# A change to a kernel

A Trainium2 kernel in raw Bass for eight cores. Each change is traced through the code before it is run; then its result is given, and at the end why.

## The inputs

From the reference program:

~~~python
kernel_name = 'mk_prb_d1_jaxref_4096_7b7665'
def setup_inputs(seed: int = 0):
    np.random.seed(seed)
    _w = jnp.asarray
    def _L0_attn_setup():
        import jax, jax.numpy as jnp
        import numpy as np
        K_FACTOR = 0.5
        key = jax.random.key(seed)
        k1, k2, k3, k4 = jax.random.split(key, 4)
        B, S, H, I = (1, 2048, 4096, 11008)
        x = jax.random.normal(k1, (B, S, H), dtype=jnp.float32)
        w_gate = jax.random.normal(k2, (I, H), dtype=jnp.float32) * 0.02
        w_up = jax.random.normal(k3, (I, H), dtype=jnp.float32) * 0.02
        w_down = jax.random.normal(k4, (H, I), dtype=jnp.float32) * 0.02
        return {'x': x, 'w_gate': w_gate, 'w_up': w_up, 'w_down': w_down}
    _L0_attn_in = _L0_attn_setup()
    def _L0_ffn_setup():
        import jax, jax.numpy as jnp
        import numpy as np
        SCALE = 16.0 / 8.0
        key = jax.random.key(seed)
        ks = jax.random.split(key, 6)
        B, S, IN, OUT, E, R = (4, 2048, 4096, 4096, 4, 8)
        x = jax.random.normal(ks[0], (B, S, IN), dtype=jnp.float32)
        W = jax.random.normal(ks[1], (OUT, IN), dtype=jnp.float32) * 0.02
        b = jax.random.normal(ks[2], (OUT,), dtype=jnp.float32) * 0.02
        A = jax.random.normal(ks[3], (E, R, IN), dtype=jnp.float32) * 0.02
        Bm = jax.random.normal(ks[4], (E, OUT, R), dtype=jnp.float32) * 0.02
        Wr = jax.random.normal(ks[5], (E, IN), dtype=jnp.float32) * 0.02
        return {'x': x, 'W': W, 'b': b, 'A': A, 'Bm': Bm, 'Wr': Wr}
    _L0_ffn_in = _L0_ffn_setup()
    _d = {
        "L0_attn_x": _L0_attn_in["x"],
        "L0_attn_w_gate": _L0_attn_in["w_gate"],
        "L0_attn_w_up": _L0_attn_in["w_up"],
        "L0_attn_w_down": _L0_attn_in["w_down"],
        "L0_ffn_W": _L0_ffn_in["W"],
        "L0_ffn_b": _L0_ffn_in["b"],
        "L0_ffn_A": _L0_ffn_in["A"],
        "L0_ffn_Bm": _L0_ffn_in["Bm"],
        "L0_ffn_Wr": _L0_ffn_in["Wr"],
    }
    _x0 = _d["L0_attn_x"]
    _d["L0_attn_x"] = jax.random.normal(jax.random.fold_in(jax.random.key(seed), 1), (2, 4096, 4096), dtype=_x0.dtype)
    del _x0
    return _d
~~~

## The kernel

This version passes the check below. Parts that the changes do not touch are left out, as marked.

~~~python
import numpy as np
import ml_dtypes
import concourse.bass as bass
import concourse.mybir as mybir
from contextlib import ExitStack
from concourse.bass_utils import run_bass_kernel_spmd
F32 = mybir.dt.float32
BF16 = mybir.dt.bfloat16
I16 = mybir.dt.int16
I32 = mybir.dt.int32
AF = mybir.ActivationFunctionType
ALU = mybir.AluOpType
# ... lines 13 to 15 left out
TCORE = 1024
H = 4096
II = 11008
NJ = 4
NTILE = 8
NCP = 43
NU = 2 * NCP
ORDER_GU = (4, 5, 1, 7, 2, 3, 6)
ORDER_OUT = (4, 5, 2, 3, 1, 7, 6)
APOS = {m: i for i, m in enumerate(ORDER_GU)}
# ... lines 26 to 31 stand in the diff
WK = 8
KBN = (11, 11, 11, 10)
KB0 = (0, 11, 22, 33)
NV = NOP * len(KBN)
# ... lines 36 to 81 left out
W_SLOT, W_LOADED = [], []
for first in ({B00: 0, B10: 1, S4: 2, B11: 3, B01: 4, "S3": 5}, {B00: 3, B10: 4, S4: 5, B11: 0, B01: 1, "S3": 2}):
# ... lines 84 to 86 left out
OUT_SLOT, OUT_LOADED = rotation({B10: 0, B00: 1, S4: 2, B11: 3, B01: 4, "S3": 5}, NV)
# ... lines 88 to 95 left out
def build_nc():
    nc = bass.Bass("TRN2", target_bir_lowering=False)
    xd = nc.dram_tensor("x", [TCORE, H], F32, kind="ExternalInput").ap()
# ... lines 99 to 107 left out
    with ExitStack() as ctx:
        BIG = ctx.enter_context(nc.sbuf_tensor("BIG", [128, 81920], BF16))
        OB = ctx.enter_context(nc.sbuf_tensor("OB", [128, 20480], BF16))
        IDENT = ctx.enter_context(nc.sbuf_tensor("IDENT", [128, 128], BF16))
        ONES = ctx.enter_context(nc.sbuf_tensor("ONES", [128, 128], BF16))
        CT = ctx.enter_context(nc.sbuf_tensor("CT", [128, 576], F32))
        QF = ctx.enter_context(nc.sbuf_tensor("QF", [128, TCORE], BF16))
        LNS = ctx.enter_context(nc.sbuf_tensor("LNS", [128, 120], F32))
        SC = ctx.enter_context(nc.sbuf_tensor("SC", [128, 512], F32))
        PSA = ctx.enter_context(nc.psum_tensor("PSA", [128, 4096], F32))
        XA = BIG[:, 0:57344].rearrange("p (m k t) -> p m k t", m=7, k=16)
        WB0 = 57344
# ... lines 120 to 122 left out
        def wslot(w, what):
            o = WB0 + 4096 * W_SLOT[w][what]
            return BIG[:, o:o + 4096]
        def oslot(v, what):
            o = D_SLOT[OUT_SLOT[v][what]]
            return BIG[:, o:o + 512 * KBN[v // NOP]]
        def aout(v, m):
            return BIG[:, D_A[m]:D_A[m] + 512 * KBN[v // NOP]].rearrange("p (k t) -> p k t", t=512)
        QD = BIG[:, 56320:56832]
        LS = BIG[:, 56832:57344]
        LB = [BIG[:, o:o + 1024].rearrange("p (n c) -> p n c", n=2) for o in (68608, 80896)]
        OF = OB[:].bitcast(F32)
        T1 = [OF[:, 512 * i:512 * i + 512] for i in range(2)]
        T2 = [OF[:, 1024 + 512 * i:1536 + 512 * i] for i in range(2)]
        T3 = [OF[:, 2048 + 512 * i:2560 + 512 * i] for i in range(2)]
        SS = [OB[:, 6144 + 2048 * i:8192 + 2048 * i].rearrange("p (q t) -> p q t", q=4) for i in range(2)]
        SSF = [OB[:, 6144 + 2048 * i:8192 + 2048 * i] for i in range(2)]
        CB = [OB[:, 10240 + 4096 * i:14336 + 4096 * i].rearrange("p (j w) -> p j w", j=NJ) for i in range(2)]
        JNKA = OB[:, 18432:19456]
        JNKD = OB[:, 19456:20480]
        PS = [OB[:, 10240 + 3584 * i:13824 + 3584 * i].rearrange("p (m t) -> p m t", m=7) for i in range(2)]
# ... lines 144 to 151 stand in the diff
               for i, q in enumerate(QUADRANTS)} for o in (2048, 1024)]
        D1 = [OF[:, 512 * j:512 * j + 512] for j in range(NJ)]
        D2 = [OF[:, 2048 + 512 * j:2560 + 512 * j] for j in range(NJ)]
        YR = [OF[:, 4096 + 2048 * i:6144 + 2048 * i].rearrange("p (j t) -> p j t", j=NJ) for i in range(3)]
        A36 = CT[:].bitcast(BF16).rearrange("p (h n) -> p h n", n=36)
# ... lines 157 to 161 left out
        QTB = SC[:, 288:416].bitcast(BF16).rearrange("p (j n) -> p j n", n=32)
# ... lines 163 to 169 left out
        BST = LNS[:, 0:48].rearrange("p (a b) -> p a b", b=6)
# ... lines 171 to 173 left out
        def bank(i):
            return PSA[:, 512 * (i % 8):512 * (i % 8) + 512]
        def bank16(i):
            return bank(i).bitcast(BF16)
        def gbank(i, k):
            return bank(5 * i + k)
        def wbank(w, grp, j):
            return bank(((0, 1), (2, 3))[(w + grp) % 2][j])
# ... lines 182 to 191 left out
        S = {n: ctx.enter_context(nc.semaphore(n)) for n in names}
        (s_id, s_a36, s_var, s_rstd, s_xn, s_xtr, s_xea, s_xed, s_lgt, s_xs, s_gsub,
# ... lines 194 to 197 left out
         s_do01, s_do00, s_do11, s_dt1, s_dw, s_eps, s_acc, s_wp, s_wa4, s_wd4, s_w5, s_wa2,
         s_wd2, s_wa3, s_wd3, s_w1, s_wa7, s_wd7, s_wa6, s_wd6, s_ws4, s_ws3, s_ws7,
         s_ws1, s_ws6, s_wde) = (S[n] for n in names)
        s_x = [ctx.enter_context(nc.semaphore(f"s_x{i}")) for i in range(4 + 2 * NTILE)]
# ... lines 202 to 206 left out
        s_wl = [[ctx.enter_context(nc.semaphore(f"s_wl{b}{i}")) for i in range(6)] for b in range(2)]
        s_ol = [ctx.enter_context(nc.semaphore(f"s_ol{i}")) for i in range(6)]
        s_wys = {q: ctx.enter_context(nc.semaphore(f"s_wys{q}")) for q in QUADRANTS}
        s_al = [ctx.enter_context(nc.semaphore(f"s_al{i}")) for i in range(7)]
        s_lb = [ctx.enter_context(nc.semaphore(f"s_lb{i}")) for i in range(2)]
        s_yl = [ctx.enter_context(nc.semaphore(f"s_yl{i}")) for i in range(3)]
# ... lines 213 to 229 stand in the diff
                n[i % 2] += 16 * 2 * (GROUPS[ITEMS[i][1]][1] - GROUPS[ITEMS[i][1]][0])
# ... lines 231 to 245 stand in the diff
            def load_unit(i):
                o = i - 2
                if i in (0, 1, NCP, NCP + 1):
                    w = NVW - 1 if i < 2 else NW - 1
                    first = i in (0, NCP)
                    e.wait_ge(s_wp, 14 * w + (2 if first else 12))
                    load_b(i, B10)
                    load_b(i, B00)
                    e.wait_ge(s_wp, 14 * w + (8 if first else 14))
                    load_b(i, B11)
                    load_b(i, B01)
                    return
                e.wait_ge(s_pr, 7 * o + 4)
                load_b(i, B10)
# ... lines 260 to 266 left out
            def load_wb(w, s):
                h, n = QUAD[s]
                b, v = divmod(w, NVW)
                o = wb_offset(v, h, n)
                e.dma_start(out=wslot(w, s), in_=wo[o:o + 128 * 512 * WK].rearrange("(p f) -> p f", p=128)
                            ).then_inc(s_wl[b][W_SLOT[w][s]], 16)
            def load_next_wb(w):
                e.wait_ge(s_wp, 14 * w + 2)
                load_wb(w + 1, B10)
                e.wait_ge(s_wp, 14 * w + 6)
                e.wait_ge(s_ws6, w + 1)
                load_wb(w + 1, B00)
                e.wait_ge(s_wp, 14 * w + 10)
                load_wb(w + 1, B11)
                e.wait_ge(s_wp, 14 * w + 12)
# ... lines 282 to 304 left out
            def load_a(kb, m):
                i = APOS[m]
# ... lines 307 to 311 left out
                            ).then_inc(s_lb[op % 2], 16)
            for q in range(4):
                e.dma_start(out=XB[0][:, 1024 * q:1024 * q + 1024], in_=xd[0:128, 1024 * q:1024 * q + 1024]
# ... lines 315 to 331 stand in the diff
            for i in range(2, NCP):
                load_unit(i)
                while k < len(ITEMS) and item_load_unit(k) <= i - 1:
# ... lines 335 to 338 left out
            load_wb(NVW, B10)
            load_wb(NVW, B00)
            e.wait_ge(s_pr, 7 * (NCP - 1) + 3)
            load_wb(NVW, B11)
            e.wait_ge(s_pr, 7 * (NCP - 1) + 5)
            e.wait_ge(s_sb, 2 * NCP)
            load_wb(NVW, B01)
            for w in range(NVW, NW - 1):
# ... lines 347 to 374 left out
            for v in range(NV):
                nxt = v + 1
                kb = v // NOP
                turn = v % NOP == NOP - 1 and nxt < NV
# ... lines 379 to 420 left out
        def _(e):
# ... lines 422 to 472 left out
            for c in range(NCP):
                e.wait_ge(s_ps, c + 1)
                kb, k = divmod(c, KBN[0])
# ... lines 476 to 487 left out
                y_store(s)
                if s + 3 < 4 * NV:
                    y_load(s + 3)
# ... lines 491 to 514 stand in the diff
                for j in range(8):
                    mm = e.transpose(bank16(7)[0:32, 128 * j:128 * j + 128], QTB[:, j, :], IDENT[:])
                mm.then_inc(s_qt, 1)
            def use_bank(i, k):
                if 5 * i + k >= 8:
                    pi, pk = divmod(5 * i + k - 8, 5)
                    e.wait_ge((s_fy, s_fz, s_fx, s_f7, s_f6)[pk], pi + 1)
            def product(i, m, k, start):
                src = gslot(i, GU_SLOT[m])
                for kk in range(16):
                    mm = e.matmul(gbank(i, k), src[:, 128 * kk:128 * kk + 128], XA[:, APOS[m], kk, :],
                                  start=(start and kk == 0), stop=(kk == 15), skip_group_check=not start)
                mm.then_inc(s_pr, 1)
            def unit(i):
                use_bank(i, 0)
                if i == 0:
                    e.wait_ge(s_wd7, NVW)
                e.wait_ge(s_sa, 3 * i + 1)
                product(i, 4, 0, True)
                use_bank(i, 1)
                if i == NCP + 1:
                    e.wait_ge(s_tho, 2)
# ... lines 537 to 549 stand in the diff
                use_bank(i, 3)
# ... lines 551 to 557 stand in the diff
                product(i, 2, 0, False)
                e.wait_ge(s_q, i + 1)
                e.wait_ge(s_sb, 2 * i + 1)
# ... lines 561 to 566 left out
            def w_product(w, p):
                b, v = divmod(w, NVW)
                pair, kb = divmod(w, 2)
                m = ORDER_OUT[p]
                grp = p % 2
                what = {4: S4, 5: B11, 2: B00, 3: "S3", 1: B11, 7: B10, 6: B01}[m]
                rhs = wslot(w, what)
                if m == 4:
                    e.wait_ge(s_ws4, w + 1)
                elif m == 5:
# ... lines 577 to 584 stand in the diff
                if w == NVW and m == 5:
# ... lines 586 to 591 stand in the diff
                    elif m == 5:
                        if w:
                            e.wait_ge(s_wa6 if kb else s_wd6, 2 * (pair + kb - 1) + j + 1)
                    elif m == 2:
                        e.wait_ge(s_wd4 if kb else s_wa4, 2 * pair + j + 1)
                    elif m == 3:
                        e.wait_ge(s_w5, 2 * w + j + 1)
                    elif m == 1:
                        e.wait_ge(s_wd2 if kb else s_wa2, 2 * pair + j + 1)
                    elif m == 7:
                        e.wait_ge(s_wd3 if kb else s_wa3, 2 * pair + j + 1)
                    else:
                        e.wait_ge(s_w1, 2 * w + j + 1)
                    c = 256 * b + 128 * j
                    for k in range(WK):
                        mm = e.matmul(wbank(w, grp, j), XA[:, APOS[m], WK * kb + k, c:c + 128],
                                      rhs[:, 512 * k:512 * k + 512], start=(k == 0 and m not in (2, 3)),
                                      stop=(k == WK - 1), skip_group_check=m in (2, 3))
                    mm.then_inc(s_wp, 1)
            def spread_thresholds():
                e.wait_ge(s_dg, 1)
                for c in range(8):
                    mm = e.matmul(bank(5 + c // 4)[:, 128 * (c % 4):128 * (c % 4) + 128], ONES[:],
# ... lines 615 to 629 stand in the diff
                a, b = aout(v, m), oslot(v, what)
                op = v % NOP
                extra = {2: (QF[:, 512:1024], LB[op % 2][:, 0, :]), 3: (QF[:, 0:512], LB[op % 2][:, 1, :]),
                         1: (QF[:, 0:512], LB[op % 2][:, 0, :]), 6: (QD, LS)}.get(m) if kb == LAST else None
                e.wait_ge(s_al[APOS[m]], 16 * (kb + 1))
                if extra:
                    e.wait_ge(s_ls, op + 1)
                for j in range(NJ):
# ... lines 638 to 640 left out
                    elif m == 5:
                        if v:
                            e.wait_ge(s_do11, 4 * (v - 1) + j + 1)
                    elif m == 2:
# ... lines 645 to 653 left out
                    for k in range(n):
                        mm = e.matmul(obank(v, grp, j), a[:, k, 128 * j:128 * j + 128], b[:, 512 * k:512 * k + 512],
                                      start=(start and k == 0),
                                      stop=(k == n - 1 and not extra), skip_group_check=not start)
                    if extra:
                        mm = e.matmul(obank(v, grp, j), extra[0][:, 128 * j:128 * j + 128], extra[1], start=False,
                                      stop=True, skip_group_check=not start)
                    mm.then_inc(s_dp, 1)
            def out_unit(v):
# ... lines 663 to 668 left out
                e.wait_ge(s_ol[OUT_SLOT[v][B11]], OUT_LOADED[v][B11])
# ... lines 670 to 674 left out
                out_product(v, 5, B11, 1, True)
                out_product(v, 2, B00, 0, False)
                e.wait_ge(s_s3, v + 1)
                out_product(v, 3, "S3", 1, False)
                e.wait_ge(s_s1, v + 1)
                out_product(v, 1, B11, 0, True)
                e.wait_ge(s_s7, v + 1)
                out_product(v, 7, B10, 1, True)
                e.wait_ge(s_s6, v + 1)
# ... lines 684 to 694 stand in the diff
                unit(i)
            for w in range(NVW, NW):
# ... lines 697 to 702 left out
        def _(e):
            def rstd(j):
# ... lines 705 to 707 left out
                e.activation(out=RSTD[:, j:j + 1], in_=LV[:, j:j + 1], func=AF.Exp, scale=-0.5)
                e.drain()
# ... lines 710 to 727 stand in the diff
                e.wait_ge(s_x[5 + 2 * t], 16)
                for q in range(4):
                    e.drain()
                    e.activation(out=JNKX, in_=XB[t][:, 1024 * q:1024 * q + 1024], func=AF.Copy,
                                 accum_out=ACC[:, q:q + 1])
                e.drain()
                e.activation(out=JNK4, in_=ACC, func=AF.Copy, scale=-1.0 / H, accum_out=NMEAN[:, t:t + 1])
            def squares_of(t):
                for q in range(4):
                    e.drain()
                    e.activation(out=JNKX, in_=XB[t][:, 1024 * q:1024 * q + 1024], func=AF.Square,
                                 bias=NMEAN[:, t:t + 1], accum_out=ACQ[:, q:q + 1])
                e.drain()
                e.activation(out=JNK4, in_=ACQ, func=AF.Copy, scale=1.0 / H, accum_out=VE[:, t:t + 1])
# ... lines 742 to 748 left out
            def bisect(it):
                e.wait_ge(s_bm, it + 1)
                for j in range(NBD, 8):
                    e.drain()
                    mm = e.activation(out=JNKA, in_=CB[j // 4][:, j % 4, :], func=AF.Sign, bias=NTM[:, j:j + 1],
                                      accum_out=C8[:, j:j + 1])
                mm.then_inc(s_ba, 1)
            def count(k, step):
# ... lines 757 to 762 left out
                for i in range(NTA * step, NTA * step + NTA):
# ... lines 764 to 766 left out
                    mm = e.activation(out=JNKA[:, 0:w], in_=CB[k % 2][:, j, 0:w], func=AF.Sign,
                                      bias=NEGT[:, c:c + 1], accum_out=CTA[:, c, g:g + 1])
                if step == 3:
                    mm.then_inc(s_ac, 1)
# ... lines 771 to 811 left out
            def out_unit(v):
# ... lines 813 to 819 left out
                for j in range(NJ):
                    e.wait_ge(s_dp, 28 * v + 8 + j + 1)
# ... lines 822 to 827 stand in the diff
                if kb:
                    if b:
                        for n in W_GAPS_ACT.get(v, ()):
# ... lines 831 to 837 stand in the diff
                    normalize(t, 2)
                    x_out(t, 1)
                    normalize(t, 3)
                    x_out(t, 2)
                    x_out(t, 3)
# ... lines 843 to 853 stand in the diff
                for p, q, sem in ((2, "10", s_wa2), (3, "01", s_wa3), (5, "00", s_wa7), (6, "11", s_wa6)):
                    for j in range(2):
                        e.wait_ge(s_wp, 14 * w + 2 * p + j + 1)
# ... lines 857 to 874 stand in the diff
                gate_unit(i)
            for w in range(NVW, NW):
# ... lines 877 to 883 left out
        def _(e):
            def stats(t):
                for k in range(8):
                    if t == 0 and k % 2 == 0:
# ... lines 888 to 894 stand in the diff
                e.drain()
# ... lines 896 to 925 stand in the diff
                e.drain()
                e.tensor_tensor(out=G4, in0=LG[:, :, 0:4], in1=GM.unsqueeze(2).broadcast_to([128, 8, 4]),
                                op=ALU.subtract).then_inc(s_gsub, 1)
            def mix():
# ... lines 930 to 938 left out
                for j in range(8):
                    mm = e.tensor_tensor(out=QTB[:, j, :].rearrange("p (e r) -> p e r", r=8),
                                         in0=LG[:, j, 4:36].rearrange("p (e r) -> p e r", r=8),
                                         in1=G4[:, j, :].unsqueeze(2).broadcast_to([128, 4, 8]), op=ALU.mult)
                mm.then_inc(s_qtb, 1)
# ... lines 944 to 1003 left out
            def count(k, step):
# ... lines 1005 to 1010 left out
                for i in range((NTH - NTA) * step, (NTH - NTA) * step + NTH - NTA):
# ... lines 1012 to 1014 left out
                    mm = e.tensor_scalar(out=JNKD[:, 0:w], in0=CB[k % 2][:, j, 0:w],
                                         scalar1=TH[:, NHALF + c:NHALF + c + 1], scalar2=None, op0=ALU.is_gt,
                                         op1=ALU.add, accum_out=CTD[:, c, g:g + 1])
                if step == 3:
                    mm.then_inc(s_dc, 1)
# ... lines 1020 to 1054 left out
            def diagonals():
                e.drain()
                for c in range(8):
                    mm = e.tensor_scalar(out=JNKD[:, 128 * c:128 * c + 128], in0=IDENT[:], scalar1=THR[:, c:c + 1],
                                         scalar2=None, op0=ALU.mult)
                mm.then_inc(s_dg, 1)
            def thresholds():
                e.wait_ge(s_thm, 1)
                for t in range(2):
                    e.tensor_copy(out=THB[:, 512 * t:512 * t + 512], in_=bank(5 + t)).then_inc(s_tho, 1)
            def ahead(i):
# ... lines 1066 to 1068 left out
                e.wait_ge(w[B10], n)
                e.wait_ge(w[B00], n)
                e.tensor_tensor(out=gslot(i, S4), in0=gslot(i, B10), in1=gslot(i, B00), op=ALU.subtract
                                ).then_inc(s_sa, 1)
                e.wait_ge(w[B11], n)
                e.tensor_tensor(out=gslot(i, S1), in0=gslot(i, B00), in1=gslot(i, B11), op=ALU.add).then_inc(s_sa, 1)
                e.tensor_tensor(out=gslot(i, B10), in0=gslot(i, B10), in1=gslot(i, B11), op=ALU.add).then_inc(s_sa, 1)
# ... lines 1076 to 1086 left out
            def products(i):
# ... lines 1088 to 1095 left out
                e.tensor_tensor(out=ps[:, APOS[4], :], in0=T2[i % 2], in1=sl[:, 3, :], op=ALU.mult).then_inc(s_p, 1)
# ... lines 1097 to 1103 left out
            def unit(i):
# ... lines 1105 to 1107 left out
                e.tensor_tensor(out=T1[i % 2], in0=T1[i % 2], in1=gbank(i, 1), op=ALU.subtract).then_inc(s_q, 1)
                e.wait_ge(s_w[i % 2][B01], 16 * (i // 2 + 1))
                e.tensor_tensor(out=gslot(i, B11), in0=gslot(i, B01), in1=gslot(i, B11), op=ALU.subtract
                                ).then_inc(s_sb, 1)
                e.tensor_tensor(out=gslot(i, B01), in0=gslot(i, B00), in1=gslot(i, B01), op=ALU.add).then_inc(s_sb, 1)
# ... lines 1113 to 1144 left out
                e.tensor_tensor(out=T2[i % 2], in0=gbank(i, 1), in1=T2[i % 2], op=ALU.subtract).then_inc(s_r, 1)
# ... lines 1146 to 1150 left out
                if i == 0:
                    e.wait_ge(s_qt, 1)
                    e.tensor_copy(out=QF[0:32, :], in_=bank16(7)[0:32, :]).then_inc(s_qe, 1)
# ... lines 1154 to 1159 left out
            def w_s4(w):
                b = w // NVW
                slot, n = W_SLOT[w], W_LOADED[w]
                e.wait_ge(s_wl[b][slot[B10]], n[B10])
                e.wait_ge(s_wl[b][slot[B00]], n[B00])
                e.tensor_tensor(out=wslot(w, S4), in0=wslot(w, B10), in1=wslot(w, B00), op=ALU.subtract
                                ).then_inc(s_ws4, 1)
            def w_unit(w):
                b, v = divmod(w, NVW)
                pair, kb = divmod(w, 2)
                slot, n = W_SLOT[w], W_LOADED[w]
                yw = YW[b]
# ... lines 1172 to 1189 stand in the diff
                e.wait_ge(s_wl[b][slot[B01]], n[B01])
                e.tensor_tensor(out=wslot(w, "S3"), in0=wslot(w, B01), in1=wslot(w, B11), op=ALU.subtract
                                ).then_inc(s_ws3, 1)
                for j in range(2):
                    e.wait_ge(s_wp, 14 * w + 2 + j + 1)
# ... lines 1195 to 1200 stand in the diff
                    threshold()
                if kb:
                    for j in range(2):
                        e.wait_ge(s_wp, 14 * w + 4 + j + 1)
                        e.tensor_tensor(out=yw["10"][:, j, :], in0=wbank(w, 0, j), in1=yw["10"][:, j, :], op=ALU.add
                                        ).then_inc(s_wd2, 1)
                    for j in range(2):
                        e.wait_ge(s_wp, 14 * w + 6 + j + 1)
                        e.tensor_tensor(out=yw["01"][:, j, :], in0=wbank(w, 1, j), in1=yw["01"][:, j, :], op=ALU.add
# ... lines 1210 to 1213 left out
                    e.tensor_tensor(out=yw["11"], in0=yw["11"], in1=yw["10"], op=ALU.subtract)
                for j in range(2):
                    e.wait_ge(s_wp, 14 * w + 8 + j + 1)
                    e.tensor_tensor(out=EW[j], in0=wbank(w, 0, j), in1=EW[j], op=ALU.add).then_inc(s_w1, 1)
# ... lines 1218 to 1227 left out
                if kb:
                    e.drain()
                    for j in range(2):
                        e.wait_ge(s_wp, 14 * w + 10 + j + 1)
                        e.tensor_tensor(out=yw["00"][:, j, :], in0=wbank(w, 1, j), in1=yw["00"][:, j, :], op=ALU.add
                                        ).then_inc(s_wd7, 1)
                    for j in range(2):
                        mm = e.tensor_tensor(out=yw["11"][:, j, :], in0=yw["11"][:, j, :], in1=EW[j], op=ALU.add)
                    mm.then_inc(s_wde, 1)
                    e.drain()
                    for j in range(2):
                        e.wait_ge(s_wp, 14 * w + 12 + j + 1)
# ... lines 1240 to 1249 left out
            def out_s4(v):
                slot, n = OUT_SLOT[v], OUT_LOADED[v]
                e.wait_ge(s_ol[slot[B10]], n[B10])
                e.wait_ge(s_ol[slot[B00]], n[B00])
                e.tensor_tensor(out=oslot(v, S4), in0=oslot(v, B10), in1=oslot(v, B00), op=ALU.subtract
                                ).then_inc(s_s4, 1)
            def out_unit(v):
                slot, n = OUT_SLOT[v], OUT_LOADED[v]
# ... lines 1258 to 1266 left out
                e.wait_ge(s_ol[slot[B11]], n[B11])
                if v:
                    e.wait_ge(s_ol[slot[B01]], n[B01])
# ... lines 1270 to 1277 left out
                    e.tensor_tensor(out=oslot(v, "S3"), in0=oslot(v, B01), in1=oslot(v, B11), op=ALU.subtract
                                    ).then_inc(s_s3, 1)
                e.tensor_tensor(out=oslot(v, B10), in0=oslot(v, B10), in1=oslot(v, B11), op=ALU.add).then_inc(s_s7, 1)
                for j in range(NJ):
                    e.wait_ge(s_dp, 28 * v + 4 + j + 1)
                    e.wait_ge(s_dy1, 4 * v + j + 1)
                    e.tensor_tensor(out=D1[j], in0=D1[j], in1=obank(v, 1, j), op=ALU.subtract).then_inc(s_dq, 1)
                if v == 0:
                    e.wait_ge(s_ol[slot[B01]], n[B01])
                    e.tensor_tensor(out=oslot(v, "S3"), in0=oslot(v, B01), in1=oslot(v, B11), op=ALU.subtract
                                    ).then_inc(s_s3, 1)
                e.tensor_tensor(out=oslot(v, B11), in0=oslot(v, B00), in1=oslot(v, B11), op=ALU.add).then_inc(s_s1, 1)
                e.tensor_tensor(out=oslot(v, B01), in0=oslot(v, B00), in1=oslot(v, B01), op=ALU.add).then_inc(s_s6, 1)
# ... lines 1291 to 1322 left out
                                    ).then_inc(s_do11, 1)
            e.memset(QF[:], 0.0).then_inc(s_qz, 1)
            e.wait_ge(s_qz, 1)
# ... lines 1326 to 1342 stand in the diff
            for w in range(NVW, NW):
                w_unit(w)
            for i in range(NCP, NU):
# ... lines 1346 to 1349 left out
def kernel(L0_attn_x, L0_attn_w_gate, L0_attn_w_up, L0_attn_w_down,
           L0_ffn_W, L0_ffn_b, L0_ffn_A, L0_ffn_Bm, L0_ffn_Wr):
    x = np.ascontiguousarray(np.asarray(L0_attn_x, dtype=np.float32).reshape(NCORES * TCORE, H))
    def spread(w):
        return np.asarray(w).astype(BF).reshape(NU, 128, H).transpose(1, 0, 2).reshape(II, H)
# ... lines 1355 to 1376 left out
~~~

## The check

Each version is built for the chip and then run in the instruction-level simulator with its race detector on. The run must end, and the outputs must be finite and agree with the reference within bounds. A version can fail by a data race, a semaphore race, a deadlock, NaN or inf, wrong values, a read of memory that it has not written, or a refusal by the build. The simulator fills memory that was never written with NaN and refuses most reads of bytes that still belong to an earlier tile.

## Change 1, to the kernel above

~~~diff
--- before.py
+++ after.py
@@ -26,6 +26,8 @@
 S4, S1, B10, B00, B11, B01 = range(6)
 GU_SLOT = {4: S4, 5: B11, 1: S1, 7: B10, 2: B00, 3: B11, 6: B01}
 QUAD = {B00: (0, 0), B01: (0, 1), B10: (1, 0), B11: (1, 1)}
+XS_ORDER = [(5, 0), (2, 0), (1, 0), (5, 1), (2, 1), (1, 1), (7, 0), (7, 1), (6, 0), (6, 1)]
+XS_AT = {mj: i + 1 for i, mj in enumerate(XS_ORDER)}
 NOP = 4
 NVW = 2 * NOP
 NW = 2 * NVW
@@ -144,8 +146,8 @@
         PR = OB[:, 17408:18432].rearrange("p (q t) -> p q t", q=2)
         MT = OB[:, 18432:20480]
         XNB = [XA[:, APOS[(5, 2)[i // 2]], 8 * (i % 2):8 * (i % 2) + 8, 384:512] for i in range(4)]
-        WBF = BIG[:, WB0:81920].bitcast(F32)
-        XB = [WBF[:, 4096:8192], WBF[:, 8192:12288], OF[:, 6144:10240], OF[:, 2048:6144]] + [OF[:, 6144:10240]] * 4
+        XB = [OF[:, 2048:6144], OF[:, 6144:10240], None, None] + [OF[:, 6144:10240]] * 4
+        XBA = {t: [XA[:, APOS[m], :, 256:512].bitcast(F32) for m in ms] for t, ms in ((2, (3, 7)), (3, (6, 4)))}
         JNKX = OB[:, 2048:3072]
         EW = [OF[:, 512 * j:512 * j + 512] for j in range(2)]
         YW = [{q: OF[:, o + 1024 * i:o + 1024 * i + 1024].rearrange("p (j t) -> p j t", j=2)
@@ -213,17 +215,22 @@
         s_yt = ctx.enter_context(nc.semaphore("s_yt"))
         s_ys = [ctx.enter_context(nc.semaphore(f"s_ys{i}")) for i in range(3)]
         blk = ctx.enter_context(nc.Block())
+        def x_part(t, i, n):
+            w = H // n
+            if t in XBA:
+                h, k = divmod(i * w // 128, 16)
+                return XBA[t][h][:, k:k + w // 128, :]
+            return XB[t][:, w * i:w * i + w]
+        def turn(t, q):
+            return 4 * t + q if t >= 4 else 8 * (q % 2) + 2 * t + q // 2
         def tile_row(t):
             tt, j = t % 2, t // 2
             return 512 * (j // 2) + 256 * tt + 128 * (j % 2)
         def evicted(e, n):
-            t, q = divmod(n, 4)
-            if t >= 4:
-                e.wait_ge(s_xea, 8 + 4 * (t - 4) + q + 1)
-            elif q < 2:
-                e.wait_ge(s_xea, 2 * t + q + 1)
+            if n >= 16:
+                e.wait_ge(s_xea, n - 7)
             else:
-                e.wait_ge(s_xed, 2 * t + q - 1)
+                e.wait_ge((s_xea, s_xed)[n % 2], n // 2 + 1)
         def ct_total(k):
             n = [0, 0]
             for i in range(k + 1):
@@ -231,15 +238,17 @@
             return n[k % 2]
         @blk.sync
         def _(e):
+            def x_half(t, h):
+                r = tile_row(t)
+                src = xd[r:r + 128, 2048 * h:2048 * h + 2048]
+                if t in XBA:
+                    src = src.rearrange("p (k c) -> p k c", c=128)
+                e.dma_start(out=x_part(t, h, 2), in_=src).then_inc(s_x[4 + 2 * t + h], 16)
             def x_tile(t):
-                r = tile_row(t)
-                if t == 4:
-                    e.wait_ge(s_xn, 12)
-                elif t > 4:
-                    e.wait_ge(s_xn, 4 * t)
+                if t >= 4:
+                    e.wait_ge(s_xn, 12 if t == 4 else 4 * t)
                 for h in range(2):
-                    e.dma_start(out=XB[t][:, 2048 * h:2048 * h + 2048], in_=xd[r:r + 128, 2048 * h:2048 * h + 2048]
-                                ).then_inc(s_x[4 + 2 * t + h], 16)
+                    x_half(t, h)
             def load_b(i, s):
                 h, n = QUAD[s]
                 e.dma_start(out=gslot(i, s), in_=wgu[i, h, n]).then_inc(s_w[i % 2][s], 16)
@@ -315,17 +324,12 @@
                             ).then_inc(s_x[q], 16)
             for t in range(1, 4):
                 x_tile(t)
-            load_wb(0, B10)
-            load_wb(0, B00)
-            e.wait_ge(s_xn, 4)
-            load_wb(0, B11)
-            e.wait_ge(s_xn, 8)
-            load_wb(0, B01)
-            x_tile(4)
+            for s in (B10, B00, B11, B01):
+                load_wb(0, s)
             for w in range(NVW - 1):
                 load_next_wb(w)
-                if w in (1, 3, 5):
-                    x_tile(5 + w // 2)
+                if w in (0, 2, 3, 5):
+                    x_tile({0: 4, 2: 5, 3: 6, 5: 7}[w])
             load_unit(0)
             load_unit(1)
             k = 0
@@ -491,24 +495,25 @@
         @blk.tensor
         def _(e):
             def x_transposes(t, q):
-                n = 4 * t + q
+                n = turn(t, q)
                 e.wait_ge(s_xn, n + 1)
                 if n >= 3:
                     evicted(e, n - 3)
                 for k in range(8):
                     mm = e.transpose(bank16(4 + n % 3)[:, 128 * k:128 * k + 128], XNB[n % 4][:, k, :], IDENT[:])
                 mm.then_inc(s_xtr, 1)
-            def logits(t):
-                for q in range(4):
-                    evicted(e, 4 * t + q)
+            def logits(t, qs):
+                for q in qs:
+                    evicted(e, turn(t, q))
                 tt, j = t % 2, t // 2
-                for hc in range(32):
-                    m = ((3, 7), (6, 4))[tt][hc // 16]
-                    kk = hc % 16
-                    jj = 4 * tt + j
-                    mm = e.matmul(bank(7)[:, 36 * jj:36 * jj + 36],
-                                  XA[:, APOS[m], kk, 128 * j:128 * j + 128], A36[:, hc, :],
-                                  start=(hc == 0), stop=(hc == 31))
+                jj = 4 * tt + j
+                for q in qs:
+                    for k in range(8):
+                        hc = 8 * q + k
+                        m = ((3, 7), (6, 4))[tt][hc // 16]
+                        mm = e.matmul(bank(7)[:, 36 * jj:36 * jj + 36],
+                                      XA[:, APOS[m], hc % 16, 128 * j:128 * j + 128], A36[:, hc, :],
+                                      start=(t == 0 and hc == 0), stop=(hc == 31), skip_group_check=True)
                 mm.then_inc(s_lgt, 1)
             def q_transposes():
                 e.wait_ge(s_qtb, 1)
@@ -537,13 +542,13 @@
                 if i == NCP:
                     e.wait_ge(s_wd7, NW)
                 if i == 0:
-                    e.wait_ge(s_xs, 16)
+                    e.wait_ge(s_xs, 26)
                 e.wait_ge(s_sa, 3 * i + 2)
                 product(i, 5, 1, True)
                 use_bank(i, 2)
                 if i == 0:
                     e.wait_ge(s_wd6, NVW)
-                    e.wait_ge(s_xs, 18)
+                    e.wait_ge(s_xs, 28)
                 elif i == 1:
                     e.wait_ge(s_qe, 1)
                 product(i, 1, 2, True)
@@ -551,7 +556,7 @@
                 if i == NCP:
                     e.wait_ge(s_wd6, NW)
                 if i == 0:
-                    e.wait_ge(s_xs, 20)
+                    e.wait_ge(s_xs, 30)
                 e.wait_ge(s_sa, 3 * i + 3)
                 product(i, 7, 3, True)
                 e.wait_ge(s_y1, i + 1)
@@ -577,8 +582,6 @@
                     e.wait_ge(s_wl[b][W_SLOT[w][B11]], W_LOADED[w][B11])
                 elif m != 2:
                     e.wait_ge({3: s_ws3, 1: s_ws1, 7: s_ws7, 6: s_ws6}[m], w + 1)
-                if w == 0 and m in (5, 2, 1, 7, 6):
-                    e.wait_ge(s_xs, {5: 4, 2: 5, 1: 6, 7: 8, 6: 10}[m])
                 if w == NVW and m == 4:
                     e.wait_ge(s_f7, NCP - 1)
                     e.wait_ge(s_f6, NCP - 1)
@@ -586,6 +589,8 @@
                     e.wait_ge(s_fy, NCP)
                     e.wait_ge(s_fz, NCP)
                 for j in range(2):
+                    if w < 2 and (m, j) in XS_AT:
+                        e.wait_ge(s_xs, 10 * w + XS_AT[m, j])
                     if m == 4:
                         if w:
                             e.wait_ge(s_wa7 if kb else s_wd7, 2 * (pair + kb - 1) + j + 1)
@@ -615,15 +620,22 @@
                                   JNKD[:, 128 * c:128 * c + 128], start=True, stop=True)
                 mm.then_inc(s_thm, 1)
             def w_unit(w):
-                tile = 4 + w // 2 if w < NVW and w % 2 else None
+                tile = {2: 4, 3: 5, 5: 6, 7: 7}.get(w)
+                first = 0 if w == 2 else 2
                 for p in range(7):
                     w_product(w, p)
-                    if tile is not None and 2 <= p < 6:
-                        x_transposes(tile, p - 2)
+                    if w == 0 and 1 <= p < 5:
+                        x_transposes(p - 1, 1)
+                        x_transposes(p - 1, 3)
+                    if tile is not None and first <= p < first + 4:
+                        x_transposes(tile, p - first)
                     if w == NW - 1 and p == 3:
                         spread_thresholds()
-                if tile is not None:
-                    logits(tile)
+                if w == 0:
+                    for t in range(4):
+                        logits(t, (1, 3))
+                elif tile is not None:
+                    logits(tile, (0, 1, 2, 3))
             def out_product(v, m, what, grp, start):
                 kb = v // NOP
                 n = KBN[kb]
@@ -684,11 +696,11 @@
                 out_product(v, 6, B01, 0, True)
             e.wait_ge(s_id, 16)
             for t in range(4):
-                for q in range(4):
-                    x_transposes(t, q)
+                x_transposes(t, 0)
+                x_transposes(t, 2)
                 if t == 0:
                     e.wait_ge(s_a36, 16)
-                logits(t)
+                logits(t, (0, 2))
             for w in range(NVW):
                 w_unit(w)
             for i in range(NCP):
@@ -710,18 +722,22 @@
                 e.activation(out=NMR[:, j:j + 1], in_=NMEAN[:, j:j + 1], func=AF.Copy, scale=RSTD[:, j:j + 1])
                 e.drain()
             def normalize(t, q):
-                n = 4 * t + q
+                n = turn(t, q)
                 if n >= 4:
                     e.wait_ge(s_xtr, n - 3)
-                e.activation(out=XNB[n % 4], in_=XB[t][:, 1024 * q:1024 * q + 1024].rearrange("p (k c) -> p k c", c=128),
+                src = x_part(t, q, 4)
+                if t not in XBA:
+                    src = src.rearrange("p (k c) -> p k c", c=128)
+                e.activation(out=XNB[n % 4], in_=src,
                              func=AF.Identity,
                              scale=RSTD[:, t:t + 1], bias=NMR[:, t:t + 1]).then_inc(s_xn, 1)
             def x_out(t, q):
                 tt, j = t % 2, t // 2
-                e.wait_ge(s_xtr, 4 * t + q + 1)
+                n = turn(t, q)
+                e.wait_ge(s_xtr, n + 1)
                 m = ((3, 7), (6, 4))[tt][q // 2]
                 e.activation(out=XA[:, APOS[m], 8 * (q % 2):8 * (q % 2) + 8, 128 * j:128 * j + 128],
-                             in_=bank16(4 + (4 * t + q) % 3).rearrange("p (k t) -> p k t", t=128),
+                             in_=bank16(4 + n % 3).rearrange("p (k t) -> p k t", t=128),
                              func=AF.Copy).then_inc(s_xea, 1)
             def sum_of(t):
                 e.wait_ge(s_x[4 + 2 * t], 16)
@@ -822,6 +838,9 @@
                     if v:
                         e.wait_ge(s_do11, 4 * (v - 1) + j + 1)
                     e.activation(out=D2[j], in_=obank(v, 0, j), func=AF.Copy).then_inc(s_dy2, 1)
+            def quarters(t):
+                normalize(t, 1)
+                normalize(t, 3)
             def w_unit(w):
                 b, v = divmod(w, NVW)
                 pair, kb = divmod(w, 2)
@@ -831,7 +850,13 @@
                             gap(n)
                         return
                     t = 4 + v // 2
+                    if t == 4:
+                        sum_of(t)
                     squares_of(t)
+                    if t == 4:
+                        for q in range(4):
+                            normalize(t, q)
+                        return
                     normalize(t, 0)
                     normalize(t, 1)
                     x_out(t, 0)
@@ -843,11 +868,19 @@
                     return
                 if w == NVW:
                     e.wait_ge(s_f6, NCP)
+                elif w == 0:
+                    quarters(0)
                 for j in range(2):
                     e.wait_ge(s_wp, 14 * w + j + 1)
                     if pair:
                         e.wait_ge(s_wde, pair)
                     e.activation(out=EW[j], in_=wbank(w, 0, j), func=AF.Copy).then_inc(s_wa4, 1)
+                if w == 0:
+                    quarters(1)
+                    x_out(0, 1)
+                elif w == 2:
+                    x_out(4, 0)
+                    x_out(4, 1)
                 if w == NVW:
                     for i in range(2):
                         e.wait_ge(s_sp[i], 16 * ((NCP + 1 - i) // 2))
@@ -857,18 +890,22 @@
                         if pair:
                             e.wait_ge(s_wys[q], 16 * pair)
                         e.activation(out=YW[b][q][:, j, :], in_=wbank(w, p % 2, j), func=AF.Copy).then_inc(sem, 1)
-                    if p == 3 and not b:
+                    if w == 0 and p < 4:
+                        quarters(p)
+                        x_out(p - 1, 1)
+                        if p == 3:
+                            x_out(3, 1)
+                    elif w == 2 and p < 4:
+                        x_out(4, p)
+                    if p == 3 and w and not b:
                         sum_of(4 + v // 2)
             e.wait_ge(s_eps, 1)
             e.activation(out=JNK4[:, 0:1], in_=EPS, func=AF.Ln)
             for t in range(4):
                 rstd(t)
                 normalize(t, 0)
-                normalize(t, 1)
                 normalize(t, 2)
                 x_out(t, 0)
-                normalize(t, 3)
-                x_out(t, 1)
             for w in range(NVW):
                 w_unit(w)
             for i in range(NCP):
@@ -888,7 +925,7 @@
                         e.wait_ge(s_x[k // 2], 16)
                     if t and k % 4 == 0:
                         e.wait_ge(s_x[4 + 2 * t + k // 4], 16)
-                    e.bn_stats(out=BST[:, k, :], in_=XB[t][:, 512 * k:512 * k + 512])
+                    e.bn_stats(out=BST[:, k, :], in_=x_part(t, k, 8))
             def variance(t):
                 e.drain()
                 e.bn_aggr(out=MV[:, t, :], in_=BST)
@@ -896,30 +933,39 @@
                 e.tensor_scalar(out=NMEAN[:, t:t + 1], in0=MV[:, t, 0:1], scalar1=-1.0, scalar2=None, op0=ALU.mult)
                 e.tensor_scalar(out=VE[:, t:t + 1], in0=MV[:, t, 1:2], scalar1=1e-5, scalar2=None, op0=ALU.add
                                 ).then_inc(s_var, 1)
-            def x_out(t):
+            def x_out(t, q):
                 tt, j = t % 2, t // 2
                 m = (7, 4)[tt]
-                for q in (2, 3):
-                    e.wait_ge(s_xtr, 4 * t + q + 1)
-                    e.tensor_copy(out=XA[:, APOS[m], 8 * (q - 2):8 * (q - 2) + 8, 128 * j:128 * j + 128],
-                                  in_=bank16(4 + (4 * t + q) % 3).rearrange("p (k t) -> p k t", t=128)
-                                  ).then_inc(s_xed, 1)
-            def x_sum(j, m):
+                n = turn(t, q)
+                e.wait_ge(s_xtr, n + 1)
+                e.tensor_copy(out=XA[:, APOS[m], 8 * (q - 2):8 * (q - 2) + 8, 128 * j:128 * j + 128],
+                              in_=bank16(4 + n % 3).rearrange("p (k t) -> p k t", t=128)).then_inc(s_xed, 1)
+            def x_sum(j, m, k0=0, k1=16):
                 def of(m):
-                    return XA[:, APOS[m], :, 128 * j:128 * j + 128]
+                    return XA[:, APOS[m], k0:k1, 128 * j:128 * j + 128]
                 a, b, op = {5: (3, 7, ALU.add), 2: (6, 4, ALU.add), 1: (3, 4, ALU.add), 7: (7, 4, ALU.subtract),
                             6: (6, 3, ALU.subtract)}[m]
                 e.tensor_tensor(out=of(m), in0=of(a), in1=of(b), op=op).then_inc(s_xs, 1)
-            def x_sums(j, which=(5, 2, 1, 7, 6)):
+            def half_sums(part, ms, js=(0, 1)):
+                for m in ms:
+                    for j in js:
+                        for t in (2 * j, 2 * j + 1):
+                            evicted(e, turn(t, part))
+                            evicted(e, turn(t, 2 + part))
+                        if m == 7:
+                            e.wait_ge(s_lgt, 4 * part + 2 * j + 2)
+                            e.drain()
+                        x_sum(j, m, 8 * part, 8 * part + 8)
+            def x_sums(j):
                 for q in range(4):
                     evicted(e, 8 * j + q)
                     evicted(e, 8 * j + 4 + q)
-                e.wait_ge(s_lgt, 2 * j + 2)
-                e.drain()
-                for m in which:
+                e.wait_ge(s_lgt, 2 * j + 6)
+                e.drain()
+                for m in (5, 2, 1, 7, 6):
                     x_sum(j, m)
             def gates():
-                e.wait_ge(s_lgt, 8)
+                e.wait_ge(s_lgt, 12)
                 e.tensor_copy(out=LG, in_=bank(7)[:, 0:288].rearrange("p (j n) -> p j n", n=36))
                 e.drain()
                 e.reduce_max(out=GM, in_=LG[:, :, 0:4], axis=AX.X)
@@ -1172,18 +1218,17 @@
                 gaps = W_GAPS_DVE.get(v, ()) if b else ()
                 if w == NVW:
                     e.wait_ge(s_pr, 7 * NCP)
-                elif w:
+                else:
                     e.wait_ge(s_wp, 14 * w)
                 e.wait_ge(s_wl[b][slot[B11]], n[B11])
-                if w == 0:
-                    for m in (7, 6):
-                        x_sum(0, m)
-                        x_sum(1, m)
                 e.tensor_tensor(out=wslot(w, B10), in0=wslot(w, B10), in1=wslot(w, B11), op=ALU.add).then_inc(s_ws7, 1)
                 if kb:
                     for j in range(2):
                         e.wait_ge(s_wp, 14 * w + j + 1)
                         e.tensor_tensor(out=EW[j], in0=wbank(w, 0, j), in1=EW[j], op=ALU.add).then_inc(s_wd4, 1)
+                    if w == 1:
+                        half_sums(1, (2,), (1,))
+                        half_sums(1, (1,), (1,))
                     e.drain()
                 else:
                     e.wait_ge(s_wa4, 2 * pair + 2)
@@ -1195,6 +1240,8 @@
                     e.tensor_tensor(out=EW[j], in0=EW[j], in1=wbank(w, 1, j), op=ALU.subtract).then_inc(s_w5, 1)
                 e.tensor_tensor(out=wslot(w, B11), in0=wslot(w, B00), in1=wslot(w, B11), op=ALU.add).then_inc(s_ws1, 1)
                 e.tensor_tensor(out=wslot(w, B01), in0=wslot(w, B00), in1=wslot(w, B01), op=ALU.add).then_inc(s_ws6, 1)
+                if w == 1:
+                    half_sums(1, (7, 6))
                 for n in gaps[:2]:
                     gap(n)
                 if w == NW - 2:
@@ -1326,17 +1373,44 @@
             e.memset(QF[32:33, :], 1.0)
             e.memset(ONES[:], 1.0)
             e.memset(EPS, 1e-5).then_inc(s_eps, 1)
+            def w_first():
+                slot, n = W_SLOT[0], W_LOADED[0]
+                half_sums(0, (5, 2, 1), (1,))
+                e.wait_ge(s_wl[0][slot[B11]], n[B11])
+                e.wait_ge(s_wl[0][slot[B01]], n[B01])
+                e.tensor_tensor(out=wslot(0, "S3"), in0=wslot(0, B01), in1=wslot(0, B11), op=ALU.subtract
+                                ).then_inc(s_ws3, 1)
+                for j in range(2):
+                    e.wait_ge(s_wa4, j + 1)
+                    e.wait_ge(s_wp, 2 + j + 1)
+                    e.tensor_tensor(out=EW[j], in0=EW[j], in1=wbank(0, 1, j), op=ALU.subtract).then_inc(s_w5, 1)
+                x_out(0, 3)
+                e.tensor_tensor(out=wslot(0, B01), in0=wslot(0, B00), in1=wslot(0, B01), op=ALU.add).then_inc(s_ws6, 1)
+                e.tensor_tensor(out=wslot(0, B10), in0=wslot(0, B10), in1=wslot(0, B11), op=ALU.add).then_inc(s_ws7, 1)
+                e.wait_ge(s_wp, 4)
+                e.tensor_tensor(out=wslot(0, B11), in0=wslot(0, B00), in1=wslot(0, B11), op=ALU.add).then_inc(s_ws1, 1)
+                x_out(1, 3)
+                half_sums(0, (7, 6))
+                x_out(2, 3)
+                for j in range(2):
+                    e.wait_ge(s_wp, 8 + j + 1)
+                    e.drain()
+                    e.tensor_tensor(out=EW[j], in0=wbank(0, 0, j), in1=EW[j], op=ALU.add).then_inc(s_w1, 1)
+                x_out(3, 3)
+                half_sums(1, (5, 2, 1), (0,))
+                w_s4(1)
+                half_sums(1, (5,), (1,))
             for t in range(4):
                 stats(t)
                 variance(t)
                 if t:
-                    x_out(t - 1)
-            x_sums(0, (5, 2, 1))
-            x_out(3)
-            e.wait_ge(s_xn, 8)
+                    x_out(t - 1, 2)
+                if t == 2:
+                    half_sums(0, (5, 2, 1), (0,))
             w_s4(0)
-            x_sums(1, (5, 2, 1))
-            for w in range(NVW):
+            x_out(3, 2)
+            w_first()
+            for w in range(1, NVW):
                 w_unit(w)
             for i in range(NCP):
                 unit(i)
~~~

### Trace

1. Hunks in diff order.
   - Constants: `XS_ORDER`/`XS_AT` map each (m, j) to a count of `s_xs`.
   - Buffers: `XB[0]`, `XB[1]` move to OF; tiles 2 and 3 go raw into XA columns 256:512 (`XBA`).
   - Helpers: `x_part`, `turn`, and a new `evicted`.
   - Sync: `x_half`; the `s_xn` waits before `load_wb(0, ...)` go; tiles 4..7 load after w = 0, 2, 3, 5.
   - PE: split transposes and logits (banks 4-6 and 7), new `s_xs` counts, interleaving in `w_unit`.
   - ACT: `normalize`, `x_out`, `quarters`, a reordered `w_unit`.
   - DVE: `x_out(t, q)`, `half_sums`, `x_sums`, gates at 12, a new `w_first` in place of `w_unit(0)`.

2. Turn numbers. For t < 4, q = 0, 2, 1, 3 give n = 2t, 2t+1, 8+2t, 9+2t. Even n is evicted by ACT (q 0 or 1), odd n by DVE, so `n // 2 + 1` is right: n = 8 needs `s_xea` 5, n = 15 needs `s_xed` 8. For n = 16, `n - 7` = 9, the first ACT eviction after eight. ACT normalizes 0..7, then pairs 8,9 up to 14,15, the same order as PE transposes.

3. Shapes of `x_part`. A half has w = 2048, giving `[:, 0:16, :]` of XBA[h]; a quarter gives 8 blocks of 128 fp32; a `bn_stats` eighth gives `[128, 4, 128]`, 512 elements per partition. Whether the builder takes that three-dimensional input is not in the printed lines, so no finding rests on it.

4. Does raw tile data collide? XBA uses m = 3, 7, 6, 4 in columns 256:512, XNB uses m = 5, 2. Tile 4 overwrites m = 3, 7 columns 256:384 in w = 2, long after normalize n = 13. `YW[0]` covers OF 2048:6144, the same words as `XB[0]`; its first write waits `s_wp` 5, and PE issues the transposes n = 8, 9 before that product, which needed `s_xn` 10. Tile 4 reuses XB[1] behind `s_xn` 12, which is turn 11, tile 1's last quarter. These close.

5. Sum counts. DVE emits (5,0),(2,0),(1,0) in the t = 2 trip, then (5,1),(2,1),(1,1), then 7 and 6 for both j: 1..10, as `XS_ORDER` says. Part 1 gives 11, 12, 13, 14 in `w_first`, 15, 16 and 17..20 in `w_unit(1)`. `x_sums(2)` reaches 25, `x_sums(3)` 30, so 26, 28 and 30 in `unit(0)` cover their planes. Overwriting m = 7 waits `s_lgt` `4 * part + 2 * j + 2`, after the logits of both tiles in that half.

6. Logits in bank 7. Only t = 0, hc = 0 has start, so its clear precedes every other column group; later columns find clear bits and overwrite, and the second half adds on set bits. The Trainium skill's PSUM page describes exactly that idiom for disjoint columns. `s_lgt` ends at 4 + 4 + 4 = 12, as `gates` expects.

7. Deadlock in w = 0? PE p = 1 needs `s_xs` 4, from DVE before any wait on w = 0 products. Transposes n = 11 need `s_xea` 5, ACT's `x_out(0, 1)`, which needs transpose 8, already issued. n = 12 needs `s_xed` 5, from `x_out(0, 3)` after `s_w5`; that needs wp 4. n = 14 needs `x_out(1, 3)`, which needs xtr 12, issued after p = 2. Products p = 5, 6 need `s_xs` 8, 10 and `s_w1`, with inputs issued earlier. Final logits need xed 8, DVE's `x_out(3, 3)` after wp 10. No cycle.

8. Weight slots in `w_first`. The removed w = 0 pass through `w_unit` ran, in order:
   - `... out=wslot(w, B11), in0=wslot(w, B00), in1=wslot(w, B11) ... s_ws1`
   - `... out=wslot(w, B01), in0=wslot(w, B00), in1=wslot(w, B01) ... s_ws6`
   
   Both read B00, and `s_ws6` comes last. `w_first` instead issues `s_ws6`, then `s_ws7`, then `e.wait_ge(s_wp, 4)`, then the `s_ws1` instruction with `in0=wslot(0, B00)`. In program order S3 reads B01 and B11 before they change, and B11 changes only after product m = 5 (wp 4).

9. Who else relies on that order? Sync's `load_next_wb(0)` does `wait_ge(s_wp, 14 * w + 6)`, `wait_ge(s_ws6, w + 1)`, `load_wb(w + 1, B00)`. Which slot is it filling? `rotation` is left out, yet six slots hold six operands. After wp 2 only S4 is dead, and B10(1) has been loaded then. At wp 6 products m = 4, 5, 2 are done; S3, B11, B10 and B01 are still to be read by m = 3, 1, 7, 6. The remaining dead slot is B00(0), slot 0, which also explains the wait on its DVE reader. So B00(1) lands in `wslot(0, B00)`.

10. Is the `s_ws1` read ordered before that DMA by another route? wp 6 is m = 2, j = 1. Its waits are `s_wa4`, `s_xs` 5 and, through the transposes before it, `s_xn` 10 and evictions 5 and 6. None follows `s_ws1`; that is first needed at p = 4. `s_ws6` at 1 is raised two instructions before the `s_ws1` read, with `s_ws7` between. Sync waits on nothing else before this load. Nothing orders the DMA write after the read.

11. Timing supports it. The Trainium skill's VectorE page gives bf16 `tensor_tensor` two elements a cycle, so the 4096-column `s_ws7` alone occupies about 2 µs before `s_ws1` even begins its own 2 µs. The DMA can be issued as soon as `s_ws6` and wp 6 arrive, so its write can fall before or inside that read; S1 of w = 0 would then mix in B00 of w = 1.

12. Remaining places. For w = 1..7 `w_unit` keeps ws1 before ws6, so the fault is limited to w = 0. B11(1) waits wp 10, after m = 1, hence after `s_ws1`. B01(1) waits wp 12, after m = 7.

13. Weighing. Turn counts, sums, logits and the wait graph close. The open access is the read of `wslot(0, B00)` for `s_ws1` against `load_wb(1, B00)`, unordered in the first weight unit on every schedule. The forecast is a data race reported there, before any output comparison.

Verdict before the run: it fails with a data race (chance of passing: 6 in 100).

### Result

The version failed with a data race.

~~~text
RaceCondition: Single-core race (core 0)
WRITE(BIG) without proper synchronization with prior op READ(BIG) which is DVE instruction #66, but this WRITE is only synchronized with DVE instructions through #64. The current op is SDMA packets on HWDGE queue of SP (qSPDynamicHW) engines 0,1,2,3,4,5,6,7,8,9,10,11,12,13,14,15 (#15 on engine 0).
Prior Instruction I-23751 : DVE TensorTensor out=[dt.bfloat16@BIG_set+69632:[[81920, 128], [1, 4096]]] in=[dt.bfloat16@BIG_set+57344:[[81920, 128], [1, 4096]], dt.bfloat16@BIG_set+69632:[[81920, 128], [1, 4096]]] op=AluOpType.add  update:S[s_ws1]++1
Current Instruction I-64 :  SP DMACopy out=[dt.bfloat16@BIG_set+57344:[[81920, 128], [1, 4096]]] in=[dt.bfloat16@wo_set+2097152:[[4096, 128], [1, 4096]]] queue=qSPDynamicHW mode=Copy oob_is_err=True cce_op=AluOpType.bypass single_packet=False ant_dge_precooked=True  update:S[s_wl00]+=16
~~~

## Trying a fix

Steps 8 to 10 found this fault. DVE #66 is the `s_ws1` add reading BIG+57344, `wslot(0, B00)`. SP's `load_wb(1, B00)` is synchronized only through #64, the `s_ws6` add. `s_ws6` must again be raised after the last reader of B00.

~~~diff
--- before.py
+++ after.py
@@ -1386,8 +1386,8 @@
                     e.tensor_tensor(out=EW[j], in0=EW[j], in1=wbank(0, 1, j), op=ALU.subtract).then_inc(s_w5, 1)
                 x_out(0, 3)
-                e.tensor_tensor(out=wslot(0, B01), in0=wslot(0, B00), in1=wslot(0, B01), op=ALU.add).then_inc(s_ws6, 1)
                 e.tensor_tensor(out=wslot(0, B10), in0=wslot(0, B10), in1=wslot(0, B11), op=ALU.add).then_inc(s_ws7, 1)
                 e.wait_ge(s_wp, 4)
                 e.tensor_tensor(out=wslot(0, B11), in0=wslot(0, B00), in1=wslot(0, B11), op=ALU.add).then_inc(s_ws1, 1)
+                e.tensor_tensor(out=wslot(0, B01), in0=wslot(0, B00), in1=wslot(0, B01), op=ALU.add).then_inc(s_ws6, 1)
                 x_out(1, 3)
                 half_sums(0, (7, 6))
~~~

With `s_ws6` last, its count covers both adds that read B00, so the load of w = 1 follows them. The moved add now also stands behind `s_wp` 4, which needs neither it nor the load, so no cycle appears. No count changes. The remaining risk is a second fault hidden behind this report, in the early `w_s4(1)`, the half sums or the lines left out; the printed orders of those close. Chance of passing: 79 in 100.

The patched version passed the check.

The run confirms that raising `s_ws6` after the `s_ws1` add closes the race; it was not run on a chip. The patch cures the fault. It adds no wait, and only puts the `s_ws6` add behind two adds. The moved add did not newly come behind `s_wp` 4, as the try said: the `s_w5` loop before it already waits for that count on the same engine. No other printed reload needs mending, and every part of the change stays. The forecast's worry about left-out lines was a guess that the pass settles for this check.

## Why change 1 failed

The rule comes from the code: `load_next_wb` lets B00 be reloaded once `s_wp` 6 covers product m == 2, its reader on PE, and `s_ws6` covers the DVE readers. So `s_ws6` has to come from the last of those or from a later DVE instruction. Before the change `w_unit` gave that order for w = 0 too.

On a chip the same order is missing: a DMA landing early would mix the next unit's B00 into the `s_ws1` sum, which product m == 1 reads. Not run.

The trace in hindsight. The forecast was right. Steps 8 to 10 decided it and hold. The result settles step 9's inference about the slot, made with `rotation` left out: BIG + 57344 is `WB0`, slot 0.

Step 3 left open whether the builder takes the three-dimensional `bn_stats` input; the build succeeded, and the patched version, which keeps that line, passed the whole check, so the input is taken and the outputs agree within the bounds. The timing in step 11 was not measured; the detector needs only the missing order.

To carry over. When instructions that share a source buffer are reordered, check that the waits before a reload of that buffer still cover every reader. A count raised by the last reader on an engine, or by a later compute instruction of that engine, covers that engine's compute readers.
